# A change to a kernel

A Trainium2 kernel in Tile for eight cores. Each change is traced through the code before it is run; then its result is given, and at the end why.

## The inputs

From the reference program:

~~~python
kernel_name = 'mk_xattn_seq_d1_seqx_r4_d6b856'
~~~

The reference program's inputs, by name, type and shape, before any split over the cores:

~~~text
x: bfloat16 [16, 256, 320]
ctx_2048: bfloat16 [16, 256, 512]
fside_Bx4x4_0: bfloat16 [16, 4, 4]
L0_xattn_w_q: bfloat16 [320, 320]
L0_xattn_w_k: bfloat16 [512, 320]
L0_xattn_w_v: bfloat16 [512, 320]
L0_xattn_w_k_ip: bfloat16 [512, 320]
L0_xattn_w_v_ip: bfloat16 [512, 320]
L0_xattn_w_out: bfloat16 [320, 320]
L0_xattn_b_out: bfloat16 [320]
~~~

## The kernel

This version passes the check below.

~~~python
import numpy as np
from concourse import bass, mybir
from concourse.libnrt import PhysicalAddress, get_fabric, logical_to_physical_core_id
BF = mybir.dt.bfloat16
F32 = mybir.dt.float32
ALU = mybir.AluOpType
ACT = mybir.ActivationFunctionType
ET = mybir.EngineType
CH = [(0, 128), (128, 96), (224, 96)]
PAIR = [(0, 0), (0, 1), (0, 2), (0, 3), (1, 0), (1, 1), (1, 2), (2, 0), (2, 1), (2, 2)]
SHIFT = 16.0
LOADS = """
tb ctx0a x0 wq ctx0b wk tf wki ctx1 bo wv wo wvi x1
""".split()
ORDER = """
w2560 T00 X0 eT00 eX0 T01 Q00 eT01 K00a MC eQ00:ACT Q02 eK00a Q01 eQ02:ACT MA S0 MO eQ01:ACT K00b E0 K02 eK00b
xb0 T10 eK02 T11 S1 eT10:ACT S2 eT11 K01 E1 K11 eK01 E2 K10 eK11 V12 eK10 xb1 S5 eV12 S4 E5 X1 MP eX1 V02 E4
ME Q10 S7 eV02 M1_1_2:Pool Q11 M5_1_2 E7 M2_0_2 Q12 S6 M4_0_3:Pool eQ11 eQ12:ACT S3 M5_0_1 E6 eQ10 V01 K12
M7_0_2:Pool E3 V00 M6_0_3 eK12 S8 M2_2_3:Pool eV01:ACT S9 eV00 E8 V11 M3_0_2:Pool P100 P000 eV11:ACT R10 S10
E9 A10 M8_0_3:Pool P010 R00 D10 A00 P011 E10 P110 M9_0_2 D00 P111 R01 S11 R11 V10 A01 E11 M10_0_3:Pool A11 S12
eV10 S13 E12 M11_0_2 P200 D01 D11 P201 OT0 P210 R20 eO0 E13 P211 M12_0_3:Pool A20 S14 R21 OM0 D20 A21 E14 S15
ot0 OT1 M13_0_2:Pool D21 P300 eO1 OT2 E15 M14_0_3 OM1 eO2 P301 ot1 P310 M15_0_2:Pool P311 R30 OM2 R31 A30 A31
P320 ot2 P321 D31 R32 OT31 D30 A32 OT30 eO31 D32 eO30 OT32 OM3a eO32 OM3b ot3
"""
def input_shard_spec():
    ax = ("core_a", "core_b", "hbm")
    return {"x": (ax, None, None), "ctx_2048": (ax, None, None), "fside_Bx4x4_0": (ax, None, None)}
def tables():
    import ml_dtypes
    r = np.arange(128)
    tb = np.zeros((128, 130), np.float32)
    tb[:, 0:128] = np.eye(128)
    tb[:, 128] = r >= 120
    sel = np.zeros((8, 2, 128), np.float32)
    for b in range(2):
        for m in range(4):
            sel[b * 4 + m, b, 120:124] = 1.0
            sel[b * 4 + m, b, 124 + m] = 1.0
    tf = np.zeros((128, 24), np.float32)
    tf[:, 0:16] = np.linspace(0.0, 1.0, 16, dtype=np.float32)
    tf[120:124, 16], tf[124:128, 16] = -1.0, 1.0
    tf[0:120, 17], tf[120:124, 17], tf[124:128, 17] = -1.0, -0.5, 0.5
    tf[:, 18] = r >= 120
    tf[:, 19] = (r // 16) % 2 == 0
    tf[:, 20] = (r // 16) % 2 == 1
    bf = ml_dtypes.bfloat16
    return tb.astype(bf), sel.reshape(8, 256).astype(bf), tf
def bc(ap, axis, n):
    v = ap.unsqueeze(axis)
    shape = list(v.shape)
    shape[axis] = n
    return v.broadcast_to(shape)
def phys(logical):
    return PhysicalAddress.from_phys(logical_to_physical_core_id(logical, 0, trn_type="TRN2"))
def kernel(tc, ins, outs):
    nc = tc.nc
    x, ctx, bbox = ins["x"], ins["ctx_2048"], ins["fside_Bx4x4_0"]
    wq, wk, wv = ins["L0_xattn_w_q"], ins["L0_xattn_w_k"], ins["L0_xattn_w_v"]
    wki, wvi, wo, bo = ins["L0_xattn_w_k_ip"], ins["L0_xattn_w_v_ip"], ins["L0_xattn_w_out"], ins["L0_xattn_b_out"]
    out = outs[0]
    tb_np, sel_np, tf_np = tables()
    tb_d = nc.inline_tensor(tb_np, name="ctb")
    sel_d = nc.inline_tensor(sel_np, name="csel")
    tf_d = nc.inline_tensor(tf_np, name="ctf")
    everyone = {ET.PE, ET.Activation, ET.DVE, ET.Pool, ET.SP}
    with (
        tc.sbuf_pool(name="cst", bufs=1) as cp,
        tc.sbuf_pool(name="wrk", bufs=2) as wp,
        tc.psum_pool(name="ps", bufs=1) as sp,
        tc.psum_pool(name="pm", bufs=3) as mp,
    ):
        recv = cp.tile([128, 4, 8, 320], BF, name="recv")
        with tc.collective(replica_groups=[list(range(8))], shared_outs=[recv[:]], sems=4) as cc:
            with tc.manual_schedule(engines=everyone):
                ots = compute(tc, nc, cp, wp, sp, mp, x, ctx, bbox, wq, wk, wv, wki, wvi, wo, bo, tb_d, sel_d, tf_d)
            gather(tc, nc, cc, recv, ots, out)
def gather(tc, nc, cc, recv, ots, out):
    fabric = get_fabric()
    for arm in tc.SwitchCoreId([ET.Pool, ET.SP], n=128):
        rank = arm.logical % 8
        root = phys(arm.logical - rank)
        if rank == 0:
            total = 0
            for r in range(1, 8):
                pa = phys(arm.logical + r)
                total += bin(fabric.get_dma_mask(pa.rid, int(pa.se_id), arm.pa.rid, int(arm.pa.se_id))).count("1")
            cc.wait_entry_barrier(synchronizes=[recv[:]])
            for u in range(4):
                b, qt = divmod(u, 2)
                dst = out.rearrange("(r b) (t p) d -> b t p r d", b=2, p=128)[b, qt]
                nc.sync.dma_start(out=dst[:, 0, :], in_=ots[u][:])
                cc.wait_inc(cc.sems[u], total, acquire=[recv[:, u]])
                nc.sync.dma_start(out=dst[:, 1:8, :], in_=recv[:, u, 1:8, :])
        else:
            mask = fabric.get_dma_mask(arm.pa.rid, int(arm.pa.se_id), root.rid, int(root.se_id))
            for u in range(4):
                cc.remote_dma(
                    recv[:, u, rank, :],
                    ots[u][:],
                    remote_sem=cc.sems[u],
                    pid=root.pnc,
                    routing_id=root.rid,
                    dma_engine_mask=mask,
                )
def compute(tc, nc, cp, wp, sp, mp, x, ctx, bbox, wq, wk, wv, wki, wvi, wo, bo, tb_d, sel_d, tf_d):
    tb = cp.tile([128, 130], BF, name="tb")
    sel = cp.tile([128, 2, 128], BF, name="sel")
    tf = cp.tile([128, 24], F32, name="tf")
    bb = cp.tile([8, 4], BF, name="bb")
    ctx_s = [cp.tile([128, 2, 512], BF, name=f"ctx{b}") for b in range(2)]
    x_s = [cp.tile([128, 2, 384], BF, name=f"x{b}") for b in range(2)]
    wk_s, wv_s, wvi_s = [cp.tile([128, 4, 320], BF, name=n) for n in ("wk_s", "wv_s", "wvi_s")]
    wki_s = cp.tile([128, 4, 352], BF, name="wki_s")
    wq_s = cp.tile([128, 3, 320], BF, name="wq_s")
    wo_s = cp.tile([128, 3, 320], BF, name="wo_s")
    bo_s = cp.tile([128, 320], BF, name="bo_s")
    zero = cp.tile([128, 512], BF, name="zero")
    junk = cp.tile([128, 1], F32, name="junk")
    cT = [cp.tile([128, 4, 256], BF, name=f"cT{b}") for b in range(2)]
    xT = [cp.tile([128, 3, 256], BF, name=f"xT{b}") for b in range(2)]
    K = [[cp.tile([128, 2, 256], BF, name=f"K{c}{b}") for b in range(2)] for c in range(3)]
    Q = [[cp.tile([128, 256], BF, name=f"Q{c}{b}") for b in range(2)] for c in range(3)]
    V0 = [cp.tile([128, 20, 17], BF, name=f"V0{b}") for b in range(2)]
    V1 = [cp.tile([128, 20, 34], BF, name=f"V1{b}") for b in range(2)]
    M01 = cp.tile([128, 2, 256], BF, name="M01")
    xb = [cp.tile([128, 2, 320], F32, name=f"xb{b}") for b in range(2)]
    ot = [cp.tile([128, 320], BF, name=f"ot{u}") for u in range(4)]
    R = cp.tile([128, 4, 2, 20], F32, name="R")
    ident = tb[:, 0:128]
    def w512(w):
        return w[:, :].rearrange("(c p) d -> p c d", p=128)
    ge = cp.tile([8, 2, 16], F32, name="ge")
    le = cp.tile([8, 2, 16], F32, name="le")
    inside = cp.tile([128, 16, 16], BF, name="inside")
    def full(t):
        return lambda e, w: e.dma_start(out=t, in_=w512(w))
    nc.vector.memset(sel[:], 0.0)
    for name in LOADS:
        if name == "tb":
            nc.scalar.dma_start(out=tb[:], in_=tb_d[:, :])
            nc.scalar.dma_start(out=wq_s[0:64, 2, :], in_=wq[256:320, :])
        elif name in ("ctx0a", "ctx0b"):
            t = name == "ctx0b"
            nc.sync.dma_start(out=ctx_s[0][:, int(t), :], in_=ctx[0, 128 * t : 128 * t + 128, :])
        elif name == "ctx1":
            nc.sync.dma_start(out=ctx_s[1][:], in_=ctx[1].rearrange("(t p) c -> p t c", p=128))
        elif name in ("x0", "x1"):
            b = int(name[1])
            nc.sync.dma_start(out=x_s[b][:, :, 0:320], in_=x[b].rearrange("(t p) c -> p t c", p=128))
        elif name == "wq":
            nc.sync.dma_start(out=wq_s[:, 0:2, :], in_=wq[0:256, :].rearrange("(c p) d -> p c d", p=128))
        elif name == "wo":
            nc.sync.dma_start(out=wo_s[:, 0, :], in_=wo[0:128, :])
            nc.sync.dma_start(out=wo_s[0:96, 1:3, :], in_=wo[128:320, :].rearrange("(c p) d -> p c d", p=96))
        elif name == "bo":
            nc.sync.dma_start(out=bo_s[:], in_=bo[:].partition_broadcast(128))
        elif name == "tf":
            nc.gpsimd.dma_start(out=tf[:], in_=tf_d[:, :])
            nc.gpsimd.dma_start(out=bb[:], in_=bbox[:, :, :].rearrange("b m c -> (b m) c"))
            nc.gpsimd.dma_start(out=sel[0:8].rearrange("k b r -> k (b r)"), in_=sel_d[:, :])
        else:
            t, w = {"wk": (wk_s, wk), "wki": (wki_s, wki), "wv": (wv_s, wv), "wvi": (wvi_s, wvi)}[name]
            nc.sync.dma_start(out=t[:, :, 0:320], in_=w512(w))
    nc.vector.memset(zero[:], 0.0)
    nc.vector.memset(junk[:], 0.0)
    nc.scalar.activation(out=junk[:], in_=junk[:], func=ACT.Exp, bias=-SHIFT, scale=0.25)
    nc.vector.memset(wq_s[64:128, 2, :], 0.0)
    for b in range(2):
        nc.vector.memset(x_s[b][:, :, 320:384], 0.0)
    nc.vector.memset(inside[:], 0.0)
    nc.vector.memset(wki_s[:, :, 320:352], 0.0)
    for b in range(2):
        nc.gpsimd.memset(V0[b][:, :, 16], 1.0)
        nc.gpsimd.memset(V1[b][:], 0.0)
        nc.gpsimd.memset(V1[b][0:120, :, 16], 1.0)
        nc.gpsimd.tensor_copy(out=V1[b][96:128, :, 33], in_=tb[96:128, 128:129].broadcast_to([32, 20]))
    live = {}
    steps = {}
    def step(name):
        def put(f):
            steps[name] = f
            return f
        return put
    def misc(name, shape, dt=F32):
        live[name] = mp.tile(shape, dt, name=name[:2], tag="m")
        return live[name]
    def copy(eng, o, i):
        if eng == "ACT":
            nc.scalar.activation(out=o, in_=i, func=ACT.Copy)
        else:
            nc.vector.tensor_copy(out=o, in_=i)
    first = (
        [(0, "k", 0), (1, "k", 0), (2, "k", 0)],
        [(3, "k", 0), (0, "k", 1)],
        [(1, "k", 1), (2, "k", 1), (3, "k", 1)],
        [(4, "q", 0), (5, "q", 0)],
        [(6, "q", 0), (7, "q", 0), (8, "q", 0)],
        [(9, "q", 0), (4, "q", 1)],
        [(5, "q", 1), (6, "q", 1), (7, "q", 1)],
        [(8, "q", 1), (9, "q", 1)],
    )
    second = [[(p, "q", qt) for p in ps] for qt in range(2) for ps in ((0, 1, 2), (3, 4), (5, 6, 7), (8, 9))]
    groups = [(0, banks) for banks in first] + [(1, banks) for banks in second]
    PT = {}
    where = {}
    PARTS = {u: [(0, 8), (8, 20)] for u in range(3)}
    PARTS[3] = [(0, 8), (8, 14), (14, 20)]
    PAIRS = {u: [[(0, 1, 2, 3)], [(4, 5, 6, 7), (8, 9)]] for u in range(2)}
    PAIRS[2] = [[(0, 1, 2), (3,)], [(4, 5, 6, 7), (8, 9)]]
    PAIRS[3] = [[(0, 1, 2), (3,)], [(4,), (5, 6)], [(7,), (8, 9)]]
    at = [wp.tile([128, 320], BF, name=f"at{u}", bufs=1) for u in range(4)]
    aT = [wp.tile([128, 3, 128], BF, name=f"aT{u}", bufs=1) for u in range(4)]
    def tok_T(b, t):
        @step(f"T{b}{t}")
        def _(eng):
            p = misc(f"T{b}{t}", [128, 4, 128], BF)
            for i in range(4):
                nc.tensor.transpose(p[:, i, :], ctx_s[b][:, t, i * 128 : (i + 1) * 128], ident)
        @step(f"eT{b}{t}")
        def _(eng):
            copy(eng, cT[b][:, :, t * 128 : t * 128 + 128], live.pop(f"T{b}{t}")[:])
    def x_T(b):
        @step(f"X{b}")
        def _(eng):
            p = misc(f"X{b}", [128, 3, 256], BF)
            for i in range(3):
                for t in range(2):
                    nc.tensor.transpose(
                        p[:, i, t * 128 : t * 128 + 128], x_s[b][:, t, i * 128 : i * 128 + 128], ident
                    )
        @step(f"eX{b}")
        def _(eng):
            copy(eng, xT[b][:], live.pop(f"X{b}")[:])
    def k_proj(name, b, c, lo, hi):
        f0, rows = CH[c]
        @step(name)
        def _(eng):
            pk = misc(name, [128, 256])
            for i in range(4):
                m = min(hi, 248)
                nc.tensor.matmul(
                    pk[0:rows, lo:m], lhsT=wk_s[:, i, f0 : f0 + rows], rhs=cT[b][:, i, lo:m], start=i == 0, stop=i == 3
                )
            if hi > 248:
                for i in range(4):
                    nc.tensor.matmul(
                        pk[:, 248:256], lhsT=wki_s[:, i, f0 : f0 + 128], rhs=cT[b][:, i, 248:256], start=i == 0, stop=i == 3
                    )
        @step("e" + name)
        def _(eng):
            nc.vector.tensor_tensor(
                out=K[c][b][0:rows, :, lo:hi],
                in0=bc(live.pop(name)[0:rows, lo:hi], 1, 2),
                in1=bc(tf[0:rows, 19:21], 2, hi - lo),
                op=ALU.mult,
            )
    def q_proj(b, c):
        f0, rows = CH[c]
        @step(f"Q{b}{c}")
        def _(eng):
            pq = misc(f"Q{b}{c}", [128, 256])
            for i in range(3):
                nc.tensor.matmul(
                    pq[0:rows, :], lhsT=wq_s[:, i, f0 : f0 + rows], rhs=xT[b][:, i, :], start=i == 0, stop=i == 2
                )
        @step(f"eQ{b}{c}")
        def _(eng):
            copy(eng, Q[c][b][0:rows, :], live.pop(f"Q{b}{c}")[0:rows, :])
    def v_proj(b, j):
        @step(f"V{b}{j}")
        def _(eng):
            pv = misc(f"V{b}{j}", [128, 320])
            t = min(j, 1)
            for i in range(4):
                nc.tensor.matmul(
                    pv[:],
                    lhsT=cT[b][:, i, t * 128 : t * 128 + 128],
                    rhs=(wvi_s if j == 2 else wv_s)[:, i, :],
                    start=i == 0,
                    stop=i == 3,
                )
        @step(f"eV{b}{j}")
        def _(eng):
            pv = live.pop(f"V{b}{j}")[:].rearrange("p (h d) -> p h d", d=16)
            if j == 0:
                copy(eng, V0[b][:, :, 0:16], pv)
            elif j == 1:
                copy(eng, V1[b][0:120, :, 0:16], pv[0:120])
            else:
                nc.vector.tensor_scalar(
                    out=V1[b][96:128, :, 17:33], in0=pv[96:128], scalar1=tf[96:128, 18:19], scalar2=None, op0=ALU.mult
                )
    @step("MC")
    def _(eng):
        g = bc(tf[0:8, 0:16], 1, 2)
        nc.vector.tensor_tensor(out=ge[:], in0=g, in1=bc(bb[:, 0:2], 2, 16), op=ALU.is_ge)
        nc.vector.tensor_tensor(out=le[:], in0=g, in1=bc(bb[:, 2:4], 2, 16), op=ALU.is_le)
    @step("MA")
    def _(eng):
        nc.vector.tensor_tensor(out=ge[:], in0=ge[:], in1=le[:], op=ALU.mult)
    @step("MO")
    def _(eng):
        nc.vector.tensor_tensor(out=inside[0:8], in0=bc(ge[:, 0], 1, 16), in1=bc(ge[:, 1], 2, 16), op=ALU.mult)
    @step("MP")
    def _(eng):
        pm = misc("MP", [128, 2, 256])
        for b in range(2):
            nc.tensor.matmul(
                pm[:, b, :], lhsT=sel[:, b, :], rhs=inside[:].rearrange("k y x -> k (y x)"), start=True, stop=True
            )
    @step("ME")
    def _(eng):
        nc.vector.tensor_scalar(
            out=M01[96:128],
            in0=live.pop("MP")[96:128],
            scalar1=tf[96:128, 16:17],
            scalar2=tf[96:128, 17:18],
            op0=ALU.mult,
            op1=ALU.is_ge,
        )
    def attention(g):
        b, banks = groups[g]
        n = len(banks)
        @step(f"S{g}")
        def _(eng):
            ps = sp.tile([128, n, 512], F32, name=f"ps{n}", tag=f"s{n}")
            live[f"S{g}"] = ps
            for z in range(4):
                for i, (pr, kind, j) in enumerate(banks):
                    c, p = PAIR[pr]
                    r = slice(32 * p, 32 * p + 32)
                    if kind == "k":
                        if z > 1:
                            continue
                        kt, par, q0, w = j, z, 0, 256
                    else:
                        kt, par, q0, w = z // 2, z % 2, j * 128, 128
                    nc.tensor.matmul(
                        ps[:, i, z * w : z * w + w],
                        lhsT=K[c][b][r, par, kt * 128 : kt * 128 + 128],
                        rhs=Q[c][b][r, q0 : q0 + w],
                        start=True,
                        stop=True,
                    )
        @step(f"E{g}")
        def _(eng):
            pt = cp.tile([128, n, 512], BF, name=f"PT{g}")
            PT[g] = pt
            nc.scalar.activation(
                out=pt[:].rearrange("p a q -> p (a q)"),
                in_=live.pop(f"S{g}")[:].rearrange("p a q -> p (a q)"),
                func=ACT.Exp,
                bias=-SHIFT,
                scale=0.25,
            )
            for i, (pr, kind, j) in enumerate(banks):
                for par in range(2):
                    for z in range(2):
                        if kind == "k":
                            where[b, 2 * pr + par, j, z] = (pt, i, par * 256 + z * 128)
                        else:
                            where[b, 2 * pr + par, z, j] = (pt, i, z * 256 + par * 128)
        def mask(lo, hi):
            @step(f"M{g}_{lo}_{hi}")
            def _(eng):
                kind, j = banks[lo][1:]
                if kind == "k":
                    v = PT[g][96:128, lo:hi].rearrange("p i (a q) -> p (i a) q", a=2)
                    m = bc(M01[96:128, b, :], 1, 2 * (hi - lo))
                else:
                    v = PT[g][96:128, lo:hi, 256:512].rearrange("p i (a q) -> p i a q", a=2)
                    m = bc(bc(M01[96:128, b, j * 128 : j * 128 + 128], 1, 2), 1, hi - lo)
                (nc.gpsimd if eng == "Pool" else nc.vector).tensor_tensor(out=v, in0=v, in1=m, op=ALU.mult)
        for lo in range(n):
            for hi in range(lo + 1, n + 1):
                mask(lo, hi)
    def unit(u):
        b, qt = divmod(u, 2)
        def part(k):
            h0, h1 = PARTS[u][k]
            n = h1 - h0
            def pv(z):
                @step(f"P{u}{k}{z}")
                def _(eng):
                    t = misc(f"P{u}{k}", [128, 12, 34]) if z == 0 else live[f"P{u}{k}"]
                    for h in [2 * pr + par for pr in PAIRS[u][k][z] for par in range(2)]:
                        for kt in (1, 0):
                            pt, i, off = where[b, h, kt, qt]
                            nc.tensor.matmul(
                                t[:, h - h0, 0 : 34 if kt else 17],
                                lhsT=pt[:, i, off : off + 128],
                                rhs=(V1 if kt else V0)[b][:, h, :],
                                start=kt == 1,
                                stop=kt == 0,
                            )
            for z in range(len(PAIRS[u][k])):
                pv(z)
            a = wp.tile([128, 2, n, 16], BF, name=f"a{u}{k}", bufs=1)
            def view():
                return live[f"P{u}{k}"][:, 0:n, :].rearrange("p h (s d) -> p s h d", s=2)
            r = R[:, u, :, h0:h1]
            @step(f"R{u}{k}")
            def _(eng):
                nc.vector.reciprocal(out=r, in_=view()[:, :, :, 16])
            @step(f"A{u}{k}")
            def _(eng):
                nc.vector.tensor_tensor(out=a[:], in0=view()[:, :, :, 0:16], in1=bc(r, 3, 16), op=ALU.mult)
                live.pop(f"P{u}{k}")
            @step(f"D{u}{k}")
            def _(eng):
                nc.vector.tensor_tensor(
                    out=at[u][:, 16 * h0 : 16 * h1].rearrange("p (h d) -> p h d", d=16),
                    in0=a[:, 0],
                    in1=a[:, 1],
                    op=ALU.add,
                )
        for k in range(len(PARTS[u])):
            part(k)
        def back(chunks, tag):
            @step(f"OT{tag}")
            def _(eng):
                pt = misc(f"OT{tag}", [128, 3, 128], BF)
                for c in chunks:
                    f0, rows = CH[c]
                    nc.tensor.transpose(pt[0:rows, c, :], at[u][:, f0 : f0 + rows], ident)
            @step(f"eO{tag}")
            def _(eng):
                pt = live.pop(f"OT{tag}")
                if 0 in chunks:
                    nc.vector.tensor_copy(out=aT[u][:, 0], in_=pt[:, 0])
                rest = [c for c in chunks if c]
                if rest:
                    sl = slice(rest[0], rest[-1] + 1)
                    nc.vector.tensor_copy(out=aT[u][0:96, sl], in_=pt[0:96, sl])
        def oproj(name, chunks):
            @step(name)
            def _(eng):
                if 0 in chunks:
                    if u == 3:
                        live[f"OM{u}"] = sp.tile([128, 3, 512], F32, name="end", tag="s3")[:, 0, 0:320]
                    else:
                        live[f"OM{u}"] = misc(f"OM{u}", [128, 320])[:]
                for c in chunks:
                    rows = CH[c][1]
                    nc.tensor.matmul(
                        live[f"OM{u}"], lhsT=aT[u][0:rows, c], rhs=wo_s[0:rows, c], start=c == 0, stop=c == 2
                    )
        if u < 3:
            back((0, 1, 2), f"{u}")
            oproj(f"OM{u}", (0, 1, 2))
        else:
            for c in range(3):
                back((c,), f"{u}{c}")
            oproj("OM3a", (0, 1))
            oproj("OM3b", (2,))
        @step(f"ot{u}")
        def _(eng):
            nc.vector.tensor_tensor(out=ot[u][:], in0=live.pop(f"OM{u}"), in1=xb[b][:, qt], op=ALU.add)
    def residual(b):
        @step(f"xb{b}")
        def _(eng):
            nc.gpsimd.tensor_tensor(out=xb[b][:], in0=x_s[b][:, :, 0:320], in1=bc(bo_s[:], 1, 2), op=ALU.add)
    for b in range(2):
        for t in range(2):
            tok_T(b, t)
        x_T(b)
        residual(b)
        for c in range(3):
            if b or c:
                k_proj(f"K{b}{c}", b, c, 0, 256)
            q_proj(b, c)
            v_proj(b, c)
    k_proj("K00a", 0, 0, 0, 128)
    k_proj("K00b", 0, 0, 128, 256)
    for g in range(16):
        attention(g)
    for u in range(4):
        unit(u)
    pw = sp.tile([128, 3, 512], F32, name="warm", tag="s3")
    def warm(cols):
        while cols > 0:
            n = min(cols, 512)
            nc.tensor.matmul(pw[:, 0, 0:n], lhsT=zero[:, 0:128], rhs=zero[:, 0:n], start=True, stop=True)
            cols -= n
    for name in ORDER.split():
        if name[0] == "w":
            warm(int(name[1:]))
        else:
            name, _, eng = name.partition(":")
            steps[name](eng)
    return ot
~~~

## The check

Each version is built for the chip and then run in the instruction-level simulator with its race detector on. The run must end, and the outputs must be finite and agree with the reference within bounds. A version can fail by a data race, a semaphore race, a deadlock, NaN or inf, wrong values, a read of memory that it has not written, or a refusal by the build. The simulator fills memory that was never written with NaN and refuses most reads of bytes that still belong to an earlier tile. Tile gives a tile its slot at its first write; tiles of one tag take their slots in the order in which the code first writes them, while other ready work may be reordered; a deadlock over slots is found when the kernel is built.

## Change 1, to the kernel above

~~~diff
--- before.py
+++ after.py
@@ -9,6 +9,7 @@
 CH = [(0, 128), (128, 96), (224, 96)]
 PAIR = [(0, 0), (0, 1), (0, 2), (0, 3), (1, 0), (1, 1), (1, 2), (2, 0), (2, 1), (2, 2)]
 SHIFT = 16.0
+LIMIT = 2.0**105
 LOADS = """
 tb ctx0a x0 wq ctx0b wk tf wki ctx1 bo wv wo wvi x1
 """.split()
@@ -70,10 +71,15 @@
         tc.psum_pool(name="pm", bufs=3) as mp,
     ):
         recv = cp.tile([128, 4, 8, 320], BF, name="recv")
-        with tc.collective(replica_groups=[list(range(8))], shared_outs=[recv[:]], sems=4) as cc:
+        flags = cp.tile([128, 8, 8], BF, name="flags")
+        every = cp.tile([128, 8, 1280], BF, name="every")
+        with tc.collective(replica_groups=[list(range(8))], shared_outs=[recv[:], flags[:], every[:]], sems=6) as cc:
             with tc.manual_schedule(engines=everyone):
-                ots = compute(tc, nc, cp, wp, sp, mp, x, ctx, bbox, wq, wk, wv, wki, wvi, wo, bo, tb_d, sel_d, tf_d)
-            gather(tc, nc, cc, recv, ots, out)
+                st = compute(tc, nc, cp, wp, sp, mp, x, ctx, bbox, wq, wk, wv, wki, wvi, wo, bo, tb_d, sel_d, tf_d)
+            gather(tc, nc, cc, recv, st["ot"], out)
+            bad = any_out_of_range(nc, cc, cp, mp, st, flags)
+            with tc.If(bad != 0):
+                recompute(nc, cc, cp, wp, sp, mp, st, every, out)
 def gather(tc, nc, cc, recv, ots, out):
     fabric = get_fabric()
     for arm in tc.SwitchCoreId([ET.Pool, ET.SP], n=128):
@@ -102,6 +108,93 @@
                     routing_id=root.rid,
                     dma_engine_mask=mask,
                 )
+def any_out_of_range(nc, cc, cp, mp, st, every):
+    R = st["R"]
+    t1 = cp.tile([128, 160], F32, name="in_lo")
+    t2 = cp.tile([128, 160], F32, name="in_both")
+    mine = cp.tile([128, 8], BF, name="flag")
+    red = cp.tile([128, 2], BF, name="flag_all")
+    ones = cp.tile([128, 1], BF, name="ones")
+    flag = cp.tile([1, 1], mybir.dt.int32, name="bad")
+    r = R[:].rearrange("p u s h -> p (u s h)")
+    nc.vector.memset(ones[:], 1.0)
+    nc.vector.tensor_scalar(out=t1[:], in0=r, scalar1=1.0 / LIMIT, scalar2=None, op0=ALU.is_ge)
+    nc.vector.scalar_tensor_tensor(out=t2[:], in0=r, scalar=LIMIT, in1=t1[:], op0=ALU.is_le, op1=ALU.mult)
+    nc.vector.tensor_reduce(out=red[:, 0:1], in_=t2[:], op=ALU.min, axis=mybir.AxisListType.X)
+    nc.vector.tensor_copy(out=mine[:], in_=red[:, 0:1].broadcast_to([128, 8]))
+    cc.remote_dma_broadcast_einops(every[:], mine[:], remote_sem=cc.sems[4], repeat="R p f -> S p R f")
+    cc.wait_inc(cc.sems[4], 16, acquire=[every[:]])
+    nc.vector.tensor_reduce(
+        out=red[:, 1:2], in_=every[:].rearrange("p r f -> p (r f)"), op=ALU.min, axis=mybir.AxisListType.X
+    )
+    ps = mp.tile([1, 1], F32, name="good", tag="m")
+    nc.tensor.matmul(ps[:], lhsT=red[:, 1:2], rhs=ones[:], start=True, stop=True)
+    nc.vector.tensor_scalar(out=flag[:], in0=ps[:], scalar1=127.5, scalar2=None, op0=ALU.is_lt)
+    return nc.values_load(flag[0:1, 0:1], min_val=0, max_val=1)
+def recompute(nc, cc, cp, wp, sp, mp, st, every, out):
+    X = mybir.AxisListType.X
+    K, Q, V0, V1, M01, ident, xb, wo_s = [st[k] for k in ("K", "Q", "V0", "V1", "M01", "ident", "xb", "wo_s")]
+    o2 = cp.tile([128, 4, 320], BF, name="o2")
+    for u in range(4):
+        b, qt = divmod(u, 2)
+        q = slice(qt * 128, qt * 128 + 128)
+        pm = mp.tile([128, 32], BF, name="pm2", tag="m")
+        nc.tensor.transpose(pm[:], M01[96:128, b, q], ident[96:128, 96:128])
+        neg = wp.tile([128, 8], F32, name="neg")
+        nc.vector.tensor_scalar(
+            out=neg[:], in0=pm[:, 24:32], scalar1=1.0, scalar2=10000.0, op0=ALU.subtract, op1=ALU.mult
+        )
+        po = sp.tile([128, 2, 512], F32, name="po2", tag="s2")
+        for h in range(20):
+            c, p = PAIR[h // 2]
+            r = slice(32 * p, 32 * p + 32)
+            ps = mp.tile([128, 256], F32, name="ps2", tag="m")
+            nc.tensor.matmul(ps[:], lhsT=Q[c][b][r, q], rhs=K[c][b][r, h % 2, :], start=True, stop=True)
+            s = wp.tile([128, 256], F32, name="s_")
+            nc.vector.tensor_scalar(out=s[:], in0=ps[:], scalar1=0.25, scalar2=None, op0=ALU.mult)
+            nc.vector.tensor_tensor(out=s[:, 248:256], in0=s[:, 248:256], in1=neg[:], op=ALU.add)
+            mx = wp.tile([128, 2], F32, name="mx")
+            sm = wp.tile([128, 2], F32, name="sm")
+            pb = wp.tile([128, 256], BF, name="pb")
+            for k, seg in enumerate((slice(0, 248), slice(248, 256))):
+                nc.vector.tensor_reduce(out=mx[:, k : k + 1], in_=s[:, seg], op=ALU.max, axis=X)
+                nc.vector.tensor_scalar(
+                    out=s[:, seg], in0=s[:, seg], scalar1=mx[:, k : k + 1], scalar2=None, op0=ALU.subtract
+                )
+            nc.scalar.activation(out=s[:], in_=s[:], func=ACT.Exp)
+            for k, seg in enumerate((slice(0, 248), slice(248, 256))):
+                nc.vector.tensor_reduce(out=sm[:, k : k + 1], in_=s[:, seg], op=ALU.add, axis=X)
+            nc.vector.reciprocal(out=sm[:], in_=sm[:])
+            for k, seg in enumerate((slice(0, 248), slice(248, 256))):
+                nc.vector.tensor_scalar(
+                    out=pb[:, seg], in0=s[:, seg], scalar1=sm[:, k : k + 1], scalar2=None, op0=ALU.mult
+                )
+            pt = mp.tile([128, 2, 128], BF, name="pt2", tag="m")
+            pT = wp.tile([128, 2, 128], BF, name="pT")
+            for k in range(2):
+                nc.tensor.transpose(pt[:, k, :], pb[:, k * 128 : k * 128 + 128], ident)
+            nc.vector.tensor_copy(out=pT[:], in_=pt[:])
+            for k, (t, v) in enumerate(((0, V0[b][:, h, 0:16]), (1, V1[b][:, h, 0:16]), (1, V1[b][:, h, 17:33]))):
+                nc.tensor.matmul(po[:, 0, 16 * h : 16 * h + 16], lhsT=pT[:, t, :], rhs=v, start=k == 0, stop=k == 2)
+        a = wp.tile([128, 320], BF, name="at2")
+        nc.vector.tensor_copy(out=a[:], in_=po[:, 0, 0:320])
+        pt = mp.tile([128, 3, 128], BF, name="ptt2", tag="m")
+        aT = wp.tile([128, 3, 128], BF, name="aT2")
+        pf = mp.tile([128, 320], F32, name="pf2", tag="m")
+        for c, (f0, rows) in enumerate(CH):
+            nc.tensor.transpose(pt[0:rows, c, :], a[:, f0 : f0 + rows], ident)
+            nc.vector.tensor_copy(out=aT[0:rows, c], in_=pt[0:rows, c])
+        for c, (f0, rows) in enumerate(CH):
+            nc.tensor.matmul(pf[:], lhsT=aT[0:rows, c], rhs=wo_s[0:rows, c], start=c == 0, stop=c == 2)
+        nc.vector.tensor_tensor(out=o2[:, u], in0=pf[:], in1=xb[b][:, qt], op=ALU.add)
+    cc.remote_dma_broadcast_einops(
+        every[:], o2[:].rearrange("p u d -> p (u d)"), remote_sem=cc.sems[5], repeat="R p f -> S p R f"
+    )
+    cc.wait_inc(cc.sems[5], 16, acquire=[every[:]])
+    for u in range(4):
+        b, qt = divmod(u, 2)
+        dst = out.rearrange("(r b) (t p) d -> b t p r d", b=2, p=128)[b, qt]
+        nc.sync.dma_start(out=dst, in_=every[:].rearrange("p r (u d) -> p u r d", u=4)[:, u])
 def compute(tc, nc, cp, wp, sp, mp, x, ctx, bbox, wq, wk, wv, wki, wvi, wo, bo, tb_d, sel_d, tf_d):
     tb = cp.tile([128, 130], BF, name="tb")
     sel = cp.tile([128, 2, 128], BF, name="sel")
@@ -488,4 +581,4 @@
         else:
             name, _, eng = name.partition(":")
             steps[name](eng)
-    return ot
+    return dict(ot=ot, R=R, K=K, Q=Q, V0=V0, V1=V1, M01=M01, ident=ident, xb=xb, wo_s=wo_s)
~~~

### Trace

1. The diff, in order.
 - `LIMIT = 2.0**105` is added.
 - `flags` [128,8,8] bf16 and `every` [128,8,1280] bf16 are added; `shared_outs` grows to three buffers and `sems` from 4 to 6.
 - `compute` now returns a dict, and `gather` takes `st["ot"]`.
 - `any_out_of_range` adds a range test of R, a broadcast on `cc.sems[4]`, one PSUM tile of tag `m`, and a register load.
 - `recompute`, under `tc.If(bad != 0)`, uses tags `m` and `s2`, new `wrk` tiles, `o2`, and `cc.sems[5]`, and rewrites `out`.

2. Space. `every` is 8·1280·2 = 20480 B per partition and `flags` is 128 B. `o2` is 2560 B, and `t1` and `t2` are 640 B each. The `wrk` additions at two slots come to about 7 KB. The existing code holds `recv` at 20480 B, forty PT banks at 1024 B (40960 B), and weights and activations of some 60 KB. The sum is around 150 KB, far below the roughly 208 KiB usable. PSUM keeps tags s3 (3 banks), s2 (2 banks) and m (3 banks), which is 8. No new tag appears there, and `po2` [128,2,512] F32 is exactly two banks.

3. Names. Does every dict entry exist at the return? `R`, `K`, `Q`, `V0`, `V1`, `M01`, `ident`, `xb`, `wo_s` and `ot` are all locals of `compute`. In `any_out_of_range` the parameter `every` is bound to `flags` by the call, so the [128,8,8] shape matches the 8-wide `mine`.

4. Is all of R written before the test reads it? R is [128,4,2,20]. `r = R[:, u, :, h0:h1]` covers heads 0–8 and 8–20 for u = 0..2, and 0–8, 8–14 and 14–20 for u = 3. ORDER contains R00, R01, R10, R11, R20, R21, R30, R31 and R32. All 160 values are written by VectorE, and Tile orders the later reads by tile access.

5. What does the test give on ordinary inputs? Column 16 of the first half is the ones column of V0 and V1. Column 33 is `tb[:,128]`, one on rows 120–127. The first sum is over exp(0.25·score − 16). The second is over the image tokens after masking.
 - Rows 120–123 stay when no box covers the pixel (−sum ≥ −0.5), and row 124+m stays inside box m. Either way at least one token survives, so no sum is structurally zero.
 - An R near e^16 to e^20 is far inside 2^±105, about 10^±31.
 - t1 is 1, t2 is 1 and the minimum is 1.

6. The flag arithmetic. `red[:, 0:1]` is 1.0 in bf16, exact. It is a minimum, so nothing is summed at low precision. `mine` copies it eight wide. After the wait, the second minimum over 64 values is 1.0. The matmul with lhsT [128,1] and rhs [128,1] gives 128 in fp32. `is_lt 127.5` gives 0 in int32. One bad lane on any core lowers the sum to 127 or less, so the cores agree on the branch.

7. Operand rules. `scalar_tensor_tensor` reads R and t1 from SBUF, both at partition 0, so the quadrant hazard between two SBUF inputs does not arise. The flag instruction has one PSUM input. TensorE writes only PSUM. The [1,1] tile is fp32.

8. Semaphores. `cc.sems[0..3]` stay with the four units, `sems[4]` serves the flag and `sems[5]` only the second broadcast. Could an early broadcast from a fast core satisfy another wait? Each count is waited once, with its own semaphore, so no other increment can reach it. The wait of 16 must equal what eight senders post. The increments of `remote_dma_broadcast_einops` are not printed; 16 is consistent with two per sender, and both uses write the same count.

9. Readiness of the receivers. Only the rank 0 arm has `cc.wait_entry_barrier(synchronizes=[recv[:]])`. Ranks 1–7 issue `cc.remote_dma` with no printed wait, so the sender's handshake must lie inside the helper. `flags` and `every` are in `shared_outs`, and neither is written locally at any earlier point. A remote write therefore has no earlier local access to collide with, and the readers sit behind `acquire=[every[:]]`. Whether the broadcast performs its own entry wait is left out of the print.

10. The branch body is built even when it is not taken. Slots of tag `m` first: per u the writes run pm2, then for twenty heads ps2 and pt2, then ptt2 and pf2.
 - pm2 is read by `neg` at once. ps2 is read into `s_`, and pt2 is copied to pT.
 - At the tail, pf2 is declared before the transposes but written after ptt2. Two of the three slots are live.
 - No write waits for a reader that comes after it.
 - `po2` on s2 is one tile per u, freed by the copy into `a`.

11. Names in `wrk`. `compute` makes `at{u}` and `aT{u}` with `bufs=1`; `recompute` makes `at2` and `aT2` in the same pool at its default of two. Do they share a tag? If so, the shapes [128,320] and [128,3,128] agree. The old tiles are dead, and even with one slot each trip's tile is read before the next write. Whether differing `bufs` under one tag is refused is not visible. This is a build risk.

12. Arithmetic of the branch, for h = 0, 7 and 19.
 - h = 0 gives pair (0,0) and rows 0–31. h = 7 gives (0,3) and rows 96–127. h = 19 gives (2,2) and rows 64–95, inside the 96 rows of chunk 2.
 - Q and K slices start on the same partition. The transpose of `M01[96:128, b, q]` uses `ident[96:128, 96:128]`, whose partitions match. Its columns 24–31 are rows 120–127.
 - `po[:, 0, 16h:16h+16]` opens with start on k = 0. By the Trainium skill's PSUM page, a first matmul clears the whole bank's written bits on the quadrants its output touches, but not its data. Each head's three matmuls finish before the next head opens, so no open sum is lost.
 - V1 columns 0–15 are zero on rows 120–127, and columns 17–32 are zero outside them.

13. `out` is written by rank 0 in `gather` and again inside the branch. Tile tracks DRAM accesses and treats the `If` as a unit. With flag 0 the second write never runs.

14. Weighing. No printed line produces a wrong value, a race or a cycle. The unclosed points are the reused names `at2` and `aT2` with a different buffer count, and the broadcast helper's handshake and count. The riskiest new access is the remote write into `flags`; `cc.wait_inc(cc.sems[4], 16, acquire=[every[:]])` closes its read. The forecast is a pass with the branch untaken, and a build refusal is the likeliest alternative.

Verdict before the run: it passes the check (chance of passing: 62 in 100).

### Result

The version was refused by the build.

~~~text
AssertionError: In a pool, same tags must have the same bufs, align_bytes and offset, but bufs 2 != 1 or align_bytes 32 != 32 or offset None != None for at2
~~~

## Trying a fix

Step 11 found it. For `at2`, bufs 2 is the `wrk` default that `name="at2"` takes in `recompute`; bufs 1 is `compute`'s `name=f"at{u}", bufs=1` at u = 2. Names serve as tags here. `aT2` repeats the slip. Both branch tiles need names of their own.

~~~diff
--- before.py
+++ after.py
@@ -177,8 +177,8 @@
             for k, (t, v) in enumerate(((0, V0[b][:, h, 0:16]), (1, V1[b][:, h, 0:16]), (1, V1[b][:, h, 17:33]))):
                 nc.tensor.matmul(po[:, 0, 16 * h : 16 * h + 16], lhsT=pT[:, t, :], rhs=v, start=k == 0, stop=k == 2)
-        a = wp.tile([128, 320], BF, name="at2")
+        a = wp.tile([128, 320], BF, name="at_re")
         nc.vector.tensor_copy(out=a[:], in_=po[:, 0, 0:320])
         pt = mp.tile([128, 3, 128], BF, name="ptt2", tag="m")
-        aT = wp.tile([128, 3, 128], BF, name="aT2")
+        aT = wp.tile([128, 3, 128], BF, name="aT_re")
         pf = mp.tile([128, 320], F32, name="pf2", tag="m")
         for c, (f0, rows) in enumerate(CH):
~~~

The names `at_re` and `aT_re` occur nowhere else in `wrk`, so each tag has one buffer count. Two slots each add 1280 and 1536 bytes per partition, well within the space left. The refusal came before the branch was fully built, so a hidden fault may remain in the register load, the `tc.If` or the broadcast inside it. Ordinary inputs leave the branch untaken, which favours a pass. Chance of passing: 75 in 100.

The patched version passed the check.

The run confirms that distinct names clear the refusal and that nothing hidden behind it fails this check; the patched version was not run on a chip. The patch cures the fault for the check. It gives up only a possible sharing of slots with `compute`'s tiles; `bufs=1` on both new tiles was another place to mend. No run tested the `aT_re` line alone, and the passing result does not show the branch's values.

## Why change 1 failed

The deciding rule comes from the message: within one pool, a tag has one buffer count. That the tag defaults to the name follows from the names in the code. Before the change, `at{u}` and `aT{u}` were the only tiles of those names in `wp`, all with `bufs=1`. The body of `tc.If(bad != 0)` is built whether or not it is taken, so an untaken branch gave no protection.

On a chip. The build refuses this version, so no program exists and nothing reaches a chip.

The trace in hindsight. Step 11 found the place and then let it go: "Whether differing `bufs` under one tag is refused is not visible. This is a build risk." It had both counts within reach, and step 14 still ranked a pass first. A tag is one set of slots with one count, and `bufs=1` beside the pool's default of two gives that set two sizes; this contradiction stood in the printed code. The rule that it is refused outright is the builder's.

Step 9 places the readiness of the receivers in an unseen helper; it has no bearing on the refusal, and the patched version passed the check with those lines unchanged. Step 8's count is right: a `repeat=` push adds 2 per sender, 16 from eight.

Step 5's "e^16 to e^20" for R ignores the number of terms: with scores near zero, 248 text tokens give about e^16/248, near e^10.5, and one to four image tokens give about e^14.6 to e^16. Its conclusion, far inside the limits, is unaffected.

To carry over. When a change adds tiles to an existing pool, compare each new name or tag, generated ones such as `f"at{u}"` included, with those already in that pool: a repeated one must have the same `bufs`, `align_bytes` and `offset`, and an omitted `bufs` means the pool's default.
